# A change to a kernel

A Trainium2 kernel in raw Bass. Each change is traced through the code before it is run; then its result is given, and at the end why.

## The inputs

From the reference program:

~~~python
kernel_name = 'mk_rec_standalone_d1_rec_r8_511c1a'
~~~

The reference program's inputs, by name, type and shape:

~~~text
r_x_dense: float32 [512, 13]
r_x_sparse: int32 [512, 26]
L0_rec_emb_tables: float32 [26, 6250, 64]
L0_rec_w1: float32 [2002, 2002]
L0_rec_b1: float32 [2002]
L0_rec_w2: float32 [2002, 1]
L0_rec_b2: float32 [1]
~~~

## The kernel

This version passes the check below. Lines that stand in the diff are not repeated here, as marked.

~~~python
from contextlib import ExitStack
import concourse.bass as bass
from concourse import mybir
ALU = mybir.AluOpType
ACT = mybir.ActivationFunctionType
AX = mybir.AxisListType
F32 = mybir.dt.float32
F32R = mybir.dt.float32r
I32 = mybir.dt.int32
U32 = mybir.dt.uint32
P = 128
BATCH, DENSE, FIELDS, VOCAB, K = 512, 13, 26, 6250, 64
PAIRS = FIELDS * (FIELDS - 1) // 2
HID = DENSE + FIELDS * K + PAIRS
BT = BATCH // P
ZT = FIELDS // 2
ROWS_G = FIELDS * FIELDS
HALF = FIELDS // 2
BLOCK_A = [9, 9, 7]
INNER = [n * HALF for n in BLOCK_A]
IT = len(BLOCK_A)
DENSE_AT = 96
NT = ZT + IT
KROWS = [P] * ZT + INNER[:-1] + [DENSE_AT + DENSE + 1]
CHUNKS = [[(0, 502), (502, 500)], [(1002, 500), (1502, 500)]]
HALF_AT = [0, 1002]
HALF_W = [1002, 1000]
HW = max(HALF_W)
RAW = 5
HL = 5
GROUPS = P // 4
PER_BANK = 4
# ... lines 33 to 97 stand in the diff
            return ctx.enter_context(nc.sbuf_tensor(name, shape, dt))
        def sem(name):
            return ctx.enter_context(nc.semaphore(name))
        x_idx = sb("x_idx", [P, BT, FIELDS], I32)
        field_base = sb("field_base", [P, BT, FIELDS], I32)
        wrap = sb("wrap", [P, BT, FIELDS], F32)
        wrapped = sb("wrapped", [P, BT, FIELDS], F32)
        clamped = sb("clamped", [P, BT, FIELDS], F32)
        row_idx = sb("row_idx", [P, BT, FIELDS], U32)
        w_row_idx = sb("w_row_idx", [P, IT], U32)
        dense = sb("dense", [P, BT, DENSE + 1], F32)
        ones = sb("ones", [P, P], F32)
        ident = sb("ident", [P, P], F32)
# ... lines 111 to 117 stand in the diff
        w_in = sb("w_in", [P, IT, HID], F32)
        w_hi = sb("w_hi", [P, HL, HW], F32R)
        w_lo = sb("w_lo", [P, HL, HW], F32R)
        w2_all = sb("w2_all", [P, HID], F32)
        b2_all = sb("b2_all", [P, 1], F32)
        parts = sb("parts", [P, BT, 4], F32)
        logit = sb("logit", [P, BT], F32)
        result = sb("result", [P, BT], F32)
        bank = [ctx.enter_context(nc.psum_tensor(f"bank{n}", [P, 512], F32)) for n in range(8)]
        idx_landed = sem("idx_landed")
# ... lines 128 to 134 stand in the diff
        ones_ready = sem("ones_ready")
        ident_ready = sem("ident_ready")
        et_pad_ready = sem("et_pad_ready")
        x_in_zero = sem("x_in_zero")
        w_in_zero = sem("w_in_zero")
        dense_ones = sem("dense_ones")
        w_in_landed = sem("w_in_landed")
        e_landed = [sem(f"e_landed{t}") for t in range(ZT)]
        w_landed = [sem(f"w_landed{n}") for n in range(RAW)]
        dense_transposed = sem("dense_transposed")
        dense_copied = sem("dense_copied")
        e_transposed = sem("e_transposed")
        et0_ready = sem("et0_ready")
        et1_ready = sem("et1_ready")
        x_hi_ready = sem("x_hi_ready")
        x_split = sem("x_split")
        w_hi_ready = sem("w_hi_ready")
        w_split = sem("w_split")
# ... lines 153 to 189 stand in the diff
            return ET[64 * r:64 * r + 64, :, :, 2 * t + f].rearrange("k g s -> k s g")
        def gram_view(src, s):
            v = src[32 * s:32 * s + FIELDS, 0:PER_BANK * 4 * FIELDS]
            return v.rearrange("i (g s j) -> i g s j", g=PER_BANK, s=4)[:, :, s, :]
# ... lines 194 to 254 stand in the diff
            sp.wait_ge(out_stored, 16)
        @block.gpsimd
        def _(pool):
            nc.gpsimd.iota(field_base[:], [[0, BT], [VOCAB, FIELDS]], base=0, channel_multiplier=0)\
              .then_inc(base_ready, 1)
            nc.gpsimd.memset(ones[:], 1.0).then_inc(ones_ready, 1)
            pool.wait_ge(ones_ready, 1)
            nc.gpsimd.affine_select(out=ident[:], in_=ones[:], compare_op=ALU.is_equal, fill=0.0, base=0,
                                    pattern=[[-1, P]], channel_multiplier=1).then_inc(ident_ready, 1)
            pool.wait_ge(idx_ready, 1)
            for pair in range(2):
                for t in range(ZT):
                    if pair == 1:
                        pool.wait_ge(e_transposed, transposed_count(0, t))
                    for r in range(2):
                        for f in range(2):
                            at = row_idx[:, 2 * pair + r, 2 * t + f:2 * t + f + 1]
# ... lines 272 to 340 stand in the diff
            dve.wait_ge(idx_step, 1)
            nc.vector.tensor_tensor(wrapped[:], x_idx[:], wrap[:], ALU.add).then_inc(idx_step, 1)
            dve.wait_ge(idx_step, 2)
            nc.vector.tensor_scalar(clamped[:], wrapped[:], 0.0, float(VOCAB - 1), ALU.max, ALU.min)\
              .then_inc(idx_step, 1)
# ... lines 346 to 405 stand in the diff
            pe.wait_ge(ident_ready, 1)
            pe.wait_ge(dense_landed, 16)
            pe.wait_ge(dense_ones, 1)
# ... lines 409 to 462 stand in the diff
                    for m, (x, w) in enumerate(((xh, hi), (xh, lo), (xl, hi))):
                        for q, (at, width) in enumerate(CHUNKS[h]):
                            cols = slice(at - HALF_AT[h], at - HALF_AT[h] + width)
# ... lines 466 to 472 stand in the diff
    from concourse.bass_utils import run_bass_kernel_spmd
    triu = {}
    for i in range(FIELDS):
        for j in range(i + 1, FIELDS):
            triu[i, j] = DENSE + FIELDS * K + len(triu)
    w_rows = np.zeros((P, IT), np.uint32)
    a0 = 0
    for m, n in enumerate(BLOCK_A):
        for a in range(n):
            for d in range(HALF):
                i, j = divmod((FIELDS + 1) * (a0 + a) + d + 1, FIELDS)
                w_rows[a * HALF + d, m] = triu[min(i, j), max(i, j)]
        a0 += n
    arrays = {
        "x_dense": np.ascontiguousarray(r_x_dense), "x_sparse": np.ascontiguousarray(r_x_sparse),
        "emb": np.ascontiguousarray(L0_rec_emb_tables), "w1": np.ascontiguousarray(L0_rec_w1),
        "b1": np.ascontiguousarray(L0_rec_b1), "w2": np.ascontiguousarray(L0_rec_w2),
        "b2": np.ascontiguousarray(L0_rec_b2), "w_rows": w_rows,
    }
    nc = bacc.Bacc("TRN2", target_bir_lowering=False, num_devices=1)
# ... lines 493 to 498 stand in the diff
~~~

## The check

Each version is built for the chip and then run in the instruction-level simulator with its race detector on. The run must end, and the outputs must be finite and agree with the reference within bounds. A version can fail by a data race, a semaphore race, a deadlock, NaN or inf, wrong values, a read of memory that it has not written, or a refusal by the build. The simulator fills memory that was never written with NaN and refuses most reads of bytes that still belong to an earlier tile. The race detector takes semaphore waits and drains, with what follows from them, as order. Queue order serves between TensorE's matmuls and transposes, except in the row-tile case below; on another engine it does not order a compute instruction's write after an earlier compute instruction's read, whatever the distance. It also counts as data races, when nothing orders them, two engines on one PSUM bank and 32-partition quadrant, reads included; two matmuls from different row tiles of one tiling mode into one bank and quadrant; and two Pool instructions in which different Q7 cores both read or both write the same 16 partitions, the cores being counted from each operand's start partition. A wait on an engine's compute instruction covers its earlier compute instructions. Most reads of SBUF or PSUM bytes last written under another tensor's name are refused, padding included.

## Change 1, to the kernel above

~~~diff
--- before.py
+++ after.py
@@ -33,65 +33,88 @@
 ROUNDS = GROUPS // PER_BANK
 AUX = 6
 LEAD = 3
+WARM = 16
 FETCH = 7
-PIECES = ([(0, t, h) for t in range(NT) for h in (0, 1)] + [(1, t, 1) for t in range(NT)]
-          + [(2, t, 0) for t in range(NT)])
-CELLS = {(0, 0): [(0, 0), (1, 4)], (0, 1): [(0, 2)],
-         (1, 1): [(1, 0), (2, 4), (3, 2)],
-         (2, 0): [(2, 0), (3, 4)]}
+PIECES = ([(0, t, h) for t in range(ZT) for h in (0, 1)]
+          + [(0, t, h) for h in (1, 0) for t in range(ZT, NT)]
+          + [(1, t, 1) for t in range(NT)] + [(2, t, 0) for t in range(NT)])
+PIECE = {key: n for n, key in enumerate(PIECES)}
+CELLS = {(0, 0): {0: 0, 1: 4}, (0, 1): {0: 2},
+         (1, 1): {1: 0, 2: 4, 3: 2},
+         (2, 0): {2: 0, 3: 4}}
+RINGED = [n for n, (ph, t, h) in enumerate(PIECES) if t < ZT]
+def products(ph, t):
+    return [("product", PIECE[ph, t, h], bt) for h in ((0, 1) if ph == 0 else (2 - ph,)) for bt in CELLS[ph, h]]
+def inner_products(ph, h, bt):
+    return [("product", PIECE[ph, t, h], bt) for t in range(ZT, NT)]
+def mixed(a, b):
+    out = []
+    for n in range(max(len(a), len(b))):
+        out += a[n:n + 1] + b[n:n + 1]
+    return out
 def make_steps():
-    steps = []
-    piece = {key: n for n, key in enumerate(PIECES)}
-    def products(ph, t):
-        out = []
-        for h in ((0, 1) if ph == 0 else (2 - ph,)):
-            out += [("product", piece[ph, t, h], c) for c in range(len(CELLS[ph, h]))]
-        return out
-    def with_gram(parts, pair, rounds):
-        out = []
-        for n, part in enumerate(parts):
-            out.append(part)
-            if n < len(rounds):
-                out.append(("gram", pair, rounds[n]))
-        return out
-    steps += [("transpose", 0, 0), ("transpose", 0, 1)]
-    for t in range(ZT - 2):
-        steps += products(0, t) + [("transpose", 0, t + 2)]
-    steps += with_gram(products(0, ZT - 2) + products(0, ZT - 1), 0, range(6))
-    steps += [("gram", 0, 6), ("gram", 0, 7), ("bounce", 0), ("transpose", 1, 0)]
-    steps += [("inner", 0, m) for m in range(IT)]
-    for m in range(IT):
-        steps += products(0, ZT + m) + [("transpose", 1, 1 + m)]
-    for t in range(9):
-        steps += products(1, t) + [("transpose", 1, t + 4)]
-    steps += with_gram([s for t in (9, 10, 11) for s in products(1, t)], 1, range(ROUNDS))
-    steps += [("bounce", 1)] + products(1, 12) + [("inner", 1, m) for m in range(IT)]
-    for m in range(IT):
-        steps += products(1, ZT + m)
-    for t in range(NT):
-        steps += products(2, t)
+    def gram(bt):
+        return [("gram", bt, rnd) for rnd in range(ROUNDS)]
+    todo = [("transpose", 0, 0)]
+    for t in range(ZT - 1):
+        p = products(0, t)
+        todo += p[:-1] + [("transpose", 0, t + 1)] + p[-1:]
+    p = products(0, ZT - 1)
+    todo += p[:1] + gram(0) + [("bounce", 0)] + p[1:] + gram(1)
+    todo += [("bounce", 1), ("constants",), ("inner", 0)]
+    todo += mixed(inner_products(0, 1, 0) + inner_products(0, 0, 0), [("transpose", 1, t) for t in range(4)])
+    todo += [("inner", 1)] + mixed(inner_products(0, 0, 1), [("transpose", 1, t) for t in (4, 5)])
+    for t in range(7):
+        p = products(1, t)
+        todo += p[:-1] + [("transpose", 1, t + 6)] + p[-1:]
+    p = [s for t in range(7, ZT) for s in products(1, t)]
+    todo += mixed(p[:8], gram(2)) + [("bounce", 2)] + mixed(p[8:16], gram(3)) + [("bounce", 3), ("inner", 2)] + p[16:]
+    todo += inner_products(1, 1, 1) + inner_products(1, 1, 2) + [("inner", 3)] + inner_products(1, 1, 3)
+    todo += [s for t in range(NT) for s in products(2, t)]
+    steps, begun, split, loaded = [], 0, 0, 0
+    left = [len(CELLS[ph, h]) for ph, t, h in PIECES]
+    bounced = False
+    for step in todo:
+        if step[0] == "product":
+            begun = max(begun, step[1])
+        while True:
+            if (split < min(begun + LEAD, len(PIECES) - 1) + 1 and (split < HL or left[split - HL] == 0)
+                    and (bounced or split not in INNER_FIRST)
+                    and (split not in RINGED or RINGED.index(split) < loaded)):
+                steps.append(("split", split))
+                split += 1
+            elif (loaded < len(RINGED) and RINGED[loaded] <= begun + FETCH
+                  and (loaded < RAW or RINGED[loaded - RAW] < split)):
+                steps.append(("load", loaded))
+                loaded += 1
+            else:
+                break
+        steps.append(step)
+        if step[0] == "product":
+            left[step[1]] -= 1
+        bounced = bounced or step[0] == "bounce"
     return steps
+INNER_FIRST = [n for n, (ph, t, h) in enumerate(PIECES) if ph == 0 and t >= ZT]
 STEPS = make_steps()
-SPLITS = [(s[1], s[2] + (ZT if s[0] == "inner" else 0)) for s in STEPS if s[0] in ("transpose", "inner")]
 PRODUCTS = [s[1:] for s in STEPS if s[0] == "product"]
-LAST_CELL = {n: len(CELLS[ph, h]) for n, (ph, t, h) in enumerate(PIECES)}
-def split_count(pair, t):
-    return SPLITS.index((pair, t)) + 1
+TRANSPOSES = [s[1:] for s in STEPS if s[0] == "transpose"]
+SPLITS = [s for s in STEPS if s[0] in ("transpose", "inner")]
+GRAMS = [s[1:] for s in STEPS if s[0] == "gram"]
+AUX_USES = [[s for s in STEPS if s[0] in ("transpose", "gram") and s[2] % 2 == b] for b in range(2)]
+COMPLETE = {}
+for _k, (_n, _bt) in enumerate(PRODUCTS):
+    if PIECES[_n][1] == NT - 1:
+        COMPLETE[_k] = (PIECES[_n][0], CELLS[PIECES[_n][0], PIECES[_n][2]][_bt])
+DRAINS = list(COMPLETE.values())
+def split_count(bt, t):
+    return SPLITS.index(("transpose", bt // 2, t) if t < ZT else ("inner", bt)) + 1
 def transposed_count(pair, t):
-    return [s for s in STEPS if s[0] == "transpose"].index(("transpose", pair, t)) + 1
-def products_through(n, cell=None):
-    return PRODUCTS.index((n, LAST_CELL[n] - 1 if cell is None else cell)) + 1
-def aux_before(step):
-    uses = {0: [("dense",)], 1: []}
-    for s in STEPS:
-        if s == step:
-            break
-        if s[0] == "transpose":
-            uses[s[2] % 2].append(s)
-        if s[0] == "gram":
-            uses[0].append(s)
-            uses[1].append(s)
-    return uses
+    return TRANSPOSES.index((pair, t)) + 1
+def gram_count(bt, rnd, b=None):
+    through = GRAMS[:GRAMS.index((bt, rnd)) + 1]
+    return len([g for g in through if b is None or g[1] % 2 == b])
+def products_through(n):
+    return max(k for k, p in enumerate(PRODUCTS) if p[0] == n) + 1
 def build(nc, x_dense, x_sparse, emb, w1, b1, w2, b2, w_rows, out, gram_dram):
     with ExitStack() as ctx:
         def sb(name, shape, dt):
@@ -111,7 +134,7 @@
         E = sb("E", [P, ZT, 2, 2, K], F32)
         ET = sb("ET", [P, GROUPS, 4, 32], F32)
         G = sb("G", [P, FIELDS, P], F32)
-        x_in = sb("x_in", [P, 2, IT, 2 * P], F32)
+        x_in = sb("x_in", [P, BT, IT, P], F32)
         x_hi = sb("x_hi", [P, NT, BATCH], F32R)
         x_lo = sb("x_lo", [P, NT, BATCH], F32R)
         w_raw = sb("w_raw", [P, RAW, HW], F32)
@@ -128,7 +151,7 @@
         base_ready = sem("base_ready")
         idx_step = sem("idx_step")
         idx_ready = sem("idx_ready")
-        small_landed = sem("small_landed")
+        w_row_idx_landed = sem("w_row_idx_landed")
         bias_landed = sem("bias_landed")
         consts_landed = sem("consts_landed")
         dense_landed = sem("dense_landed")
@@ -153,37 +176,28 @@
         products_done = sem("products_done")
         drained = sem("drained")
         gram_done = sem("gram_done")
-        g0_copied = sem("g0_copied")
-        g1_copied = sem("g1_copied")
+        g_copied = [sem(f"g_copied{b}") for b in range(2)]
         g_stored = sem("g_stored")
         x_in_landed = sem("x_in_landed")
         logit_ready = sem("logit_ready")
         result_ready = sem("result_ready")
         out_stored = sem("out_stored")
         emb_rows = emb.rearrange("f v k -> (f v) k")
-        gram_store = [gram_dram[pair].rearrange("(i j) b -> i j b", i=FIELDS) for pair in range(2)]
         z_rows = w1[DENSE:DENSE + FIELDS * K, :].rearrange("(t p) n -> t p n", p=P)
-        ring = {}
-        for n, (ph, t, h) in enumerate(PIECES):
-            if t < ZT:
-                ring[n] = len(ring)
         def w_source(n):
             ph, t, h = PIECES[n]
             if t < ZT:
-                return w_raw[0:P, ring[n] % RAW, 0:HALF_W[h]]
+                return w_raw[0:P, RINGED.index(n) % RAW, 0:HALF_W[h]]
             return w_in[0:KROWS[t], t - ZT, HALF_AT[h]:HALF_AT[h] + HALF_W[h]]
         def w_parts(n):
             ph, t, h = PIECES[n]
             return (w_hi[0:KROWS[t], n % HL, 0:HALF_W[h]], w_lo[0:KROWS[t], n % HL, 0:HALF_W[h]])
         def x_parts(pair, t):
             b = slice(2 * pair * P, (2 * pair + 2) * P)
-            return x_hi[0:KROWS[t], t, b], x_lo[0:KROWS[t], t, b]
-        def wait_w(eng, n):
-            if PIECES[n][1] < ZT:
-                eng.wait_ge(w_landed[ring[n] % RAW], 16 * (ring[n] // RAW + 1))
-            else:
-                eng.wait_ge(w_in_landed, 16 * IT)
-                eng.wait_ge(bias_landed, 32)
+            return x_hi[:, t, b], x_lo[:, t, b]
+        def x_inner_parts(bt):
+            b = slice(bt * P, (bt + 1) * P)
+            return x_hi[:, ZT:NT, b], x_lo[:, ZT:NT, b]
         def et_view(src, r, f):
             return src[64 * f:64 * f + 64, r * P:(r + 1) * P].rearrange("k (s g) -> k s g", s=4)
         def et_place(r, t, f):
@@ -194,61 +208,46 @@
         def gram_place(r, s, rnd):
             v = G[32 * r:32 * r + FIELDS, :, 32 * s + PER_BANK * rnd:32 * s + PER_BANK * (rnd + 1)]
             return v.rearrange("i j g -> i g j")
-        first_use = {}
-        last_use = {}
-        for k, (n, c) in enumerate(PRODUCTS):
-            ph, t, h = PIECES[n]
-            bt, b0 = CELLS[ph, h][c]
-            if t == 0:
-                first_use[k] = (ph, b0)
-            if t == NT - 1:
-                last_use[k] = (ph, b0)
-        drain_order = [last_use[k] for k in sorted(last_use)]
         block = ctx.enter_context(nc.Block())
         @block.sync
         def _(sp):
             sp.dma_start(x_idx[:], x_sparse.rearrange("(p t) f -> p t f", t=BT)).then_inc(idx_landed, 16)
-            def load(n):
-                if n not in ring:
-                    return
-                ph, t, h = PIECES[n]
-                if ring[n] >= RAW:
-                    before = next(m for m in ring if ring[m] == ring[n] - RAW)
-                    sp.wait_ge(w_split, before + 1)
-                sp.dma_start(w_source(n), z_rows[t, :, HALF_AT[h]:HALF_AT[h] + HALF_W[h]])\
-                  .then_inc(w_landed[ring[n] % RAW], 16)
-            for n in range(FETCH):
-                load(n)
-                if n == 1:
-                    sp.wait_ge(w_in_zero, 1)
-                    last = NT - 1 - ZT
-                    sp.dma_start(w_in[DENSE_AT:DENSE_AT + DENSE, last, :], w1[0:DENSE, :])\
-                      .then_inc(bias_landed, 16)
-                    sp.dma_start(w_in[DENSE_AT + DENSE:DENSE_AT + DENSE + 1, last, :],
-                                 b1.rearrange("(a n) -> a n", a=1)).then_inc(bias_landed, 16)
             for step in STEPS:
-                if step[0] == "product" and step[2] == 0 and step[1] + FETCH < len(PIECES):
-                    load(step[1] + FETCH)
+                if step[0] == "load":
+                    m = step[1]
+                    ph, t, h = PIECES[RINGED[m]]
+                    if m == 2:
+                        sp.wait_ge(e_landed[0], 64)
+                    if m >= RAW:
+                        sp.wait_ge(w_split, RINGED[m - RAW] + 1)
+                    sp.dma_start(w_source(RINGED[m]), z_rows[t, :, HALF_AT[h]:HALF_AT[h] + HALF_W[h]])\
+                      .then_inc(w_landed[m % RAW], 16)
+                    if m == RAW - 1:
+                        sp.wait_ge(w_in_zero, 1)
+                        sp.dma_start(w_in[DENSE_AT:DENSE_AT + DENSE, IT - 1, :], w1[0:DENSE, :])\
+                          .then_inc(bias_landed, 16)
+                        sp.dma_start(w_in[DENSE_AT + DENSE:DENSE_AT + DENSE + 1, IT - 1, :],
+                                     b1.rearrange("(a n) -> a n", a=1)).then_inc(bias_landed, 16)
+                if step[0] == "constants":
+                    sp.dma_start(w2_all[:], w2.rearrange("n o -> (o n)").partition_broadcast(P))\
+                      .then_inc(consts_landed, 16)
+                    sp.dma_start(b2_all[:], b2.partition_broadcast(P)).then_inc(consts_landed, 16)
                 if step[0] == "bounce":
-                    pair = step[1]
-                    sp.wait_ge(g0_copied, ROUNDS * (pair + 1))
-                    sp.wait_ge(g1_copied, ROUNDS * (pair + 1))
-                    for r in range(2):
-                        sp.dma_start(gram_store[pair][:, :, r * P:(r + 1) * P], G[32 * r:32 * r + FIELDS])\
-                          .then_inc(g_stored, 16)
-                    sp.wait_ge(g_stored, 32 * (pair + 1))
-                    sp.wait_ge(x_in_zero, 1)
+                    bt = step[1]
+                    r = bt % 2
+                    for b in range(2):
+                        sp.wait_ge(g_copied[b], gram_count(bt, ROUNDS - 1, b))
+                    sp.dma_start(gram_dram[bt].rearrange("(i j) b -> i j b", i=FIELDS), G[32 * r:32 * r + FIELDS])\
+                      .then_inc(g_stored, 16)
+                    sp.wait_ge(g_stored, 16 * (bt + 1))
+                    if bt == 0:
+                        sp.wait_ge(x_in_zero, 2)
                     a0 = 0
-                    for m in range(IT):
-                        n = BLOCK_A[m]
-                        lo = (FIELDS + 1) * a0 + 1
-                        rows = gram_dram[pair, lo:lo + n * (FIELDS + 1), :] if m < IT - 1 else None
-                        if rows is None:
-                            lead = gram_dram[pair, lo - 1:lo - 1 + n * (FIELDS + 1), :]
-                            src = lead.rearrange("(a d) b -> a d b", a=n)[:, 1:1 + HALF, :]
-                        else:
-                            src = rows.rearrange("(a d) b -> a d b", a=n)[:, 0:HALF, :]
-                        sp.dma_start(x_in[0:INNER[m], pair, m, :], src).then_inc(x_in_landed, 16)
+                    for m, n in enumerate(BLOCK_A):
+                        flat = gram_dram[bt, (FIELDS + 1) * a0:(FIELDS + 1) * (a0 + n), :]
+                        sp.dma_start(x_in[0:INNER[m], bt, m, :],
+                                     flat.rearrange("(a d) b -> a d b", a=n)[:, 1:1 + HALF, :])\
+                          .then_inc(x_in_landed, 16)
                         a0 += n
             sp.wait_ge(result_ready, 1)
             sp.dma_start(out.rearrange("(p t) o -> p (t o)", t=BT), result[:]).then_inc(out_stored, 16)
@@ -272,69 +271,65 @@
                             nc.gpsimd.indirect_dma_start(
                                 out=E[:, t, r, f, :], out_offset=None, in_=emb_rows,
                                 in_offset=bass.IndirectOffsetOnAxis(ap=at, axis=0)).then_inc(e_landed[t], 16)
-                    if pair == 0 and t == ZT // 2:
-                        pool.wait_ge(small_landed, 16)
-                        pool.wait_ge(w_in_zero, 1)
-                        for m in range(IT):
-                            nc.gpsimd.indirect_dma_start(
-                                out=w_in[0:INNER[m], m, :], out_offset=None, in_=w1,
-                                in_offset=bass.IndirectOffsetOnAxis(ap=w_row_idx[0:INNER[m], m:m + 1], axis=0))\
-                              .then_inc(w_in_landed, 16)
+                if pair == 0:
+                    pool.wait_ge(w_row_idx_landed, 16)
+                    pool.wait_ge(w_in_zero, 1)
+                    for m in range(IT):
+                        nc.gpsimd.indirect_dma_start(
+                            out=w_in[0:INNER[m], m, :], out_offset=None, in_=w1,
+                            in_offset=bass.IndirectOffsetOnAxis(ap=w_row_idx[0:INNER[m], m:m + 1], axis=0))\
+                          .then_inc(w_in_landed, 16)
         @block.scalar
         def _(act):
-            act.dma_start(dense[:, :, 0:DENSE], x_dense.rearrange("(p t) d -> p t d", t=BT),
-                          ).then_inc(dense_landed, 16)
-            act.dma_start(w_row_idx[:], w_rows).then_inc(small_landed, 16)
-            act.dma_start(w2_all[:], w2.rearrange("n o -> (o n)").partition_broadcast(P)).then_inc(consts_landed, 16)
-            act.dma_start(b2_all[:], b2.partition_broadcast(P)).then_inc(consts_landed, 16)
-            def split_w(n):
-                wait_w(act, n)
-                if n >= HL:
-                    act.wait_ge(products_done, products_through(n - HL))
-                nc.scalar.copy(w_parts(n)[0], w_source(n)).then_inc(w_hi_ready, 1)
-            for n in range(LEAD):
-                split_w(n)
+            act.dma_start(dense[:, :, 0:DENSE], x_dense.rearrange("(p t) d -> p t d", t=BT))\
+               .then_inc(dense_landed, 16)
+            act.dma_start(w_row_idx[:], w_rows).then_inc(w_row_idx_landed, 16)
             act.wait_ge(dense_transposed, 1)
             act.wait_ge(x_in_zero, 1)
             nc.scalar.copy(x_in[DENSE_AT:DENSE_AT + DENSE + 1, :, IT - 1, :],
-                           bank[AUX][0:DENSE + 1, :].rearrange("p (a b) -> p a b", a=2)).then_inc(dense_copied, 1)
-            nx = ntr = ngr = 0
+                           bank[AUX][0:DENSE + 1, :].rearrange("p (a b) -> p a b", a=BT)).then_inc(dense_copied, 1)
             for step in STEPS:
-                if step[0] == "product" and step[2] == 0 and step[1] + LEAD < len(PIECES):
-                    split_w(step[1] + LEAD)
+                if step[0] == "split":
+                    n = step[1]
+                    if PIECES[n][1] < ZT:
+                        m = RINGED.index(n)
+                        act.wait_ge(w_landed[m % RAW], 16 * (m // RAW + 1))
+                    else:
+                        act.wait_ge(w_in_landed, 16 * IT)
+                        act.wait_ge(bias_landed, 32)
+                    if n >= HL:
+                        act.wait_ge(products_done, products_through(n - HL))
+                    nc.scalar.copy(w_parts(n)[0], w_source(n)).then_inc(w_hi_ready, 1)
                 if step[0] == "transpose":
                     pair, t = step[1:]
                     src = bank[AUX + t % 2]
-                    ntr += 1
-                    act.wait_ge(e_transposed, ntr)
-                    if pair == 1 and t == 0:
-                        act.wait_ge(gram_done, ROUNDS)
+                    act.wait_ge(e_transposed, transposed_count(pair, t))
+                    nc.scalar.copy(x_parts(pair, t)[0], src[:, 0:2 * P]).then_inc(x_hi_ready, 1)
+                    if pair == 1:
+                        act.wait_ge(gram_done, gram_count(1, ROUNDS - 1))
                     for f in range(2):
-                        nc.scalar.copy(et_place(0, t, f), et_view(src, 0, f)).then_inc(et0_ready, 1)
-                    nc.scalar.copy(x_parts(pair, t)[0], src[:, 0:2 * P]).then_inc(x_hi_ready, 1)
-                if step[0] == "gram":
-                    ngr += 1
-                    act.wait_ge(gram_done, ngr)
-                    if step[2] == 0 and step[1] == 1:
-                        act.wait_ge(g_stored, 32)
+                        last = nc.scalar.copy(et_place(0, t, f), et_view(src, 0, f))
+                    last.then_inc(et0_ready, 1)
+                if step[0] == "gram" and step[2] % 2 == 0:
+                    bt, rnd = step[1:]
+                    act.wait_ge(gram_done, gram_count(bt, rnd))
+                    if bt >= 2:
+                        act.wait_ge(g_stored, 16 * (bt - 1))
                     for s in range(4):
-                        last = nc.scalar.copy(gram_place(0, s, step[2]), gram_view(bank[AUX], s))
-                    last.then_inc(g0_copied, 1)
+                        last = nc.scalar.copy(gram_place(bt % 2, s, rnd), gram_view(bank[AUX + rnd % 2], s))
+                    last.then_inc(g_copied[rnd % 2], 1)
                 if step[0] == "inner":
-                    pair, m = step[1:]
-                    act.wait_ge(x_in_landed, 16 * IT * (pair + 1))
-                    if m == IT - 1:
+                    bt = step[1]
+                    act.wait_ge(x_in_landed, 16 * IT * (bt + 1))
+                    act.wait_ge(x_in_zero, 2)
+                    if bt == 0:
                         act.wait_ge(dense_copied, 1)
-                    nc.scalar.copy(x_parts(pair, ZT + m)[0], x_in[0:KROWS[ZT + m], pair, m, :])\
-                      .then_inc(x_hi_ready, 1)
+                    nc.scalar.copy(x_inner_parts(bt)[0], x_in[:, bt, :, :]).then_inc(x_hi_ready, 1)
             act.wait_ge(logit_ready, 1)
             act.wait_ge(consts_landed, 32)
             nc.scalar.activation(result[:], logit[:], ACT.Sigmoid, bias=b2_all[:, 0:1]).then_inc(result_ready, 1)
         @block.vector
         def _(dve):
-            nc.vector.memset(x_in[64:P, :, IT - 1, :], 0.0).then_inc(x_in_zero, 1)
-            nc.vector.memset(w_in[64:P, IT - 1, :], 0.0).then_inc(w_in_zero, 1)
-            nc.vector.memset(ET[:, :, :, FIELDS:32], 0.0).then_inc(et_pad_ready, 1)
             nc.vector.memset(dense[:, :, DENSE:DENSE + 1], 1.0).then_inc(dense_ones, 1)
             dve.wait_ge(idx_landed, 16)
             nc.vector.tensor_scalar(wrap[:], x_idx[:], 0.0, float(VOCAB), ALU.is_lt, ALU.mult).then_inc(idx_step, 1)
@@ -346,60 +341,54 @@
             dve.wait_ge(idx_step, 3)
             dve.wait_ge(base_ready, 1)
             nc.vector.tensor_tensor(row_idx[:], clamped[:], field_base[:], ALU.add).then_inc(idx_ready, 1)
-            def split_w(n):
-                dve.wait_ge(w_hi_ready, n + 1)
-                hi, lo = w_parts(n)
-                nc.vector.tensor_tensor(lo, w_source(n), hi.bitcast(F32), ALU.subtract).then_inc(w_split, 1)
-            def drain(k):
-                n, c = PRODUCTS[k]
-                ph, t, h = PIECES[n]
-                bt, b0 = CELLS[ph, h][c]
-                dve.wait_ge(products_done, k + 1)
-                for q, (at, width) in enumerate(CHUNKS[h]):
-                    nc.vector.scalar_tensor_tensor(
-                        out=bank[b0 + q][:, 0:width], in0=bank[b0 + q][:, 0:width], scalar=0.0,
-                        in1=w2_all[:, at:at + width], op0=ALU.max, op1=ALU.mult,
-                        accum_out=parts[:, bt, 2 * h + q:2 * h + q + 1]).then_inc(drained, 1)
-            for n in range(LEAD):
-                split_w(n)
-            nx = ngr = k = 0
+            nc.vector.memset(x_in[64:P, :, IT - 1, :], 0.0).then_inc(x_in_zero, 1)
+            nc.vector.memset(x_in[96:P, :, 0:IT - 1, :], 0.0).then_inc(x_in_zero, 1)
+            nc.vector.memset(w_in[64:P, IT - 1, :], 0.0).then_inc(w_in_zero, 1)
+            nc.vector.memset(ET[:, :, :, FIELDS:32], 0.0).then_inc(et_pad_ready, 1)
             for step in STEPS:
-                if step[0] == "product":
-                    if step[2] == 0 and step[1] + LEAD < len(PIECES):
-                        split_w(step[1] + LEAD)
-                    if k in last_use:
-                        if k == min(last_use):
-                            dve.wait_ge(consts_landed, 32)
-                        drain(k)
-                    k += 1
+                if step[0] == "split":
+                    n = step[1]
+                    dve.wait_ge(w_hi_ready, n + 1)
+                    hi, lo = w_parts(n)
+                    nc.vector.tensor_tensor(lo, w_source(n), hi.bitcast(F32), ALU.subtract).then_inc(w_split, 1)
                 if step[0] == "transpose":
                     pair, t = step[1:]
-                    nx += 1
-                    dve.wait_ge(x_hi_ready, nx)
+                    dve.wait_ge(x_hi_ready, SPLITS.index(step) + 1)
+                    dve.wait_ge(et0_ready, transposed_count(pair, t))
                     hi, lo = x_parts(pair, t)
                     nc.vector.tensor_tensor(lo, bank[AUX + t % 2][:, 0:2 * P], hi.bitcast(F32), ALU.subtract)\
                       .then_inc(x_split, 1)
-                    if pair == 1 and t == 0:
-                        dve.wait_ge(gram_done, ROUNDS)
+                    if pair == 1:
+                        dve.wait_ge(gram_done, gram_count(1, ROUNDS - 1))
                     for f in range(2):
-                        nc.vector.tensor_copy(et_place(1, t, f), et_view(bank[AUX + t % 2], 1, f))\
-                          .then_inc(et1_ready, 1)
-                if step[0] == "gram":
-                    ngr += 1
-                    dve.wait_ge(gram_done, ngr)
-                    if step[2] == 0 and step[1] == 1:
-                        dve.wait_ge(g_stored, 32)
+                        last = nc.vector.tensor_copy(et_place(1, t, f), et_view(bank[AUX + t % 2], 1, f))
+                    last.then_inc(et1_ready, 1)
+                if step[0] == "gram" and step[2] % 2 == 1:
+                    bt, rnd = step[1:]
+                    dve.wait_ge(gram_done, gram_count(bt, rnd))
+                    if bt >= 2:
+                        dve.wait_ge(g_stored, 16 * (bt - 1))
                     for s in range(4):
-                        last = nc.vector.tensor_copy(gram_place(1, s, step[2]), gram_view(bank[AUX + 1], s))
-                    last.then_inc(g1_copied, 1)
+                        last = nc.vector.tensor_copy(gram_place(bt % 2, s, rnd), gram_view(bank[AUX + rnd % 2], s))
+                    last.then_inc(g_copied[rnd % 2], 1)
                 if step[0] == "inner":
-                    pair, m = step[1:]
-                    nx += 1
-                    dve.wait_ge(x_hi_ready, nx)
-                    hi, lo = x_parts(pair, ZT + m)
-                    nc.vector.tensor_tensor(lo, x_in[0:KROWS[ZT + m], pair, m, :], hi.bitcast(F32), ALU.subtract)\
+                    bt = step[1]
+                    dve.wait_ge(x_hi_ready, SPLITS.index(step) + 1)
+                    hi, lo = x_inner_parts(bt)
+                    nc.vector.tensor_tensor(lo, x_in[:, bt, :, :], hi.bitcast(F32), ALU.subtract)\
                       .then_inc(x_split, 1)
-            dve.wait_ge(drained, 2 * len(drain_order))
+                if step[0] == "product" and PIECES[step[1]][1] == NT - 1:
+                    n, bt = step[1:]
+                    ph, t, h = PIECES[n]
+                    if (ph, CELLS[ph, h][bt]) == DRAINS[0]:
+                        dve.wait_ge(consts_landed, 32)
+                    dve.wait_ge(products_done, PRODUCTS.index((n, bt)) + 1)
+                    for q, (at, width) in enumerate(CHUNKS[h]):
+                        cell = bank[CELLS[ph, h][bt] + q][:, 0:width]
+                        nc.vector.scalar_tensor_tensor(
+                            out=cell, in0=cell, scalar=0.0, in1=w2_all[:, at:at + width], op0=ALU.max,
+                            op1=ALU.mult, accum_out=parts[:, bt, 2 * h + q:2 * h + q + 1]).then_inc(drained, 1)
+            dve.wait_ge(drained, 2 * len(DRAINS))
             nc.vector.tensor_reduce(logit[:], parts[:], AX.X, ALU.add).then_inc(logit_ready, 1)
         @block.tensor
         def _(pe):
@@ -409,54 +398,49 @@
             for bt in range(BT):
                 last = nc.tensor.transpose(bank[AUX][0:DENSE + 1, bt * P:(bt + 1) * P], dense[:, bt, :], ident[:])
             last.then_inc(dense_transposed, 1)
-            seen = [0] * ZT
-            def wait_aux(step, b):
-                before = aux_before(step)[b]
-                if not before:
-                    return
-                s = before[-1]
-                if s[0] == "dense":
-                    pe.wait_ge(dense_copied, 1)
-                elif s[0] == "transpose":
-                    pe.wait_ge(et1_ready, 2 * transposed_count(s[1], s[2]))
+            for n in range(WARM):
+                nc.tensor.matmul(bank[0][:, 0:P], ident[:], ones[:], start=True, stop=True)
+            def wait_aux(step):
+                uses = AUX_USES[step[2] % 2]
+                n = uses.index(step)
+                if n == 0:
+                    if step[2] % 2 == 0:
+                        pe.wait_ge(dense_copied, 1)
+                elif uses[n - 1][0] == "transpose":
+                    pe.wait_ge(et1_ready, transposed_count(*uses[n - 1][1:]))
                 else:
-                    pe.wait_ge((g0_copied, g1_copied)[b], ROUNDS * s[1] + s[2] + 1)
-            k = 0
+                    pe.wait_ge(g_copied[step[2] % 2], gram_count(*uses[n - 1][1:], b=step[2] % 2))
             for step in STEPS:
                 if step[0] == "transpose":
                     pair, t = step[1:]
                     pe.wait_ge(e_landed[t], 64 * (pair + 1))
-                    wait_aux(step, t % 2)
-                    dst = bank[AUX + t % 2]
+                    wait_aux(step)
                     for r in range(2):
-                        last = nc.tensor.transpose(dst[:, r * P:(r + 1) * P],
+                        last = nc.tensor.transpose(bank[AUX + t % 2][:, r * P:(r + 1) * P],
                                                    E[:, t, r, :, :].rearrange("p f k -> p (f k)"), ident[:])
                     last.then_inc(e_transposed, 1)
                 if step[0] == "gram":
-                    pair, rnd = step[1:]
-                    wait_aux(step, 0)
-                    wait_aux(step, 1)
+                    bt, rnd = step[1:]
+                    r = bt % 2
+                    wait_aux(step)
                     if rnd == 0:
-                        pe.wait_ge(et0_ready, FIELDS * (pair + 1))
-                        pe.wait_ge(et1_ready, FIELDS * (pair + 1))
-                        if pair == 0:
+                        pe.wait_ge((et0_ready, et1_ready)[r], ZT * (bt // 2 + 1))
+                        if bt == 0:
                             pe.wait_ge(et_pad_ready, 1)
                     for q in range(PER_BANK):
-                        for r in range(2):
-                            e = ET[64 * r:64 * r + 64, PER_BANK * rnd + q]
-                            last = nc.tensor.matmul(
-                                bank[AUX + r][:, q * 4 * FIELDS:(q + 1) * 4 * FIELDS],
-                                e.rearrange("k s f -> k (s f)"), e[:, :, 0:FIELDS], start=True, stop=True)
+                        e = ET[64 * r:64 * r + 64, PER_BANK * rnd + q]
+                        last = nc.tensor.matmul(
+                            bank[AUX + rnd % 2][:, q * 4 * FIELDS:(q + 1) * 4 * FIELDS],
+                            e.rearrange("k s f -> k (s f)"), e[:, :, 0:FIELDS], start=True, stop=True)
                     last.then_inc(gram_done, 1)
                 if step[0] == "product":
-                    n, c = step[1:]
+                    n, bt = step[1:]
                     ph, t, h = PIECES[n]
-                    bt, b0 = CELLS[ph, h][c]
-                    if c == 0:
-                        pe.wait_ge(w_split, n + 1)
-                    pe.wait_ge(x_split, split_count(bt // 2, t))
+                    b0 = CELLS[ph, h][bt]
+                    pe.wait_ge(w_split, n + 1)
+                    pe.wait_ge(x_split, split_count(bt, t))
                     if t == 0 and ph > 0:
-                        pe.wait_ge(drained, 2 * (drain_order.index((ph - 1, b0)) + 1))
+                        pe.wait_ge(drained, 2 * (DRAINS.index((ph - 1, b0)) + 1))
                     hi, lo = w_parts(n)
                     xh = x_hi[0:KROWS[t], t, bt * P:(bt + 1) * P]
                     xl = x_lo[0:KROWS[t], t, bt * P:(bt + 1) * P]
@@ -466,7 +450,6 @@
                             last = nc.tensor.matmul(bank[b0 + q][:, 0:width], x, w[:, cols],
                                                     start=(t == 0 and m == 0), stop=(t == NT - 1 and m == 2))
                     last.then_inc(products_done, 1)
-                    k += 1
 def kernel(r_x_dense, r_x_sparse, L0_rec_emb_tables, L0_rec_w1, L0_rec_b1, L0_rec_w2, L0_rec_b2):
     import numpy as np
     import concourse.bacc as bacc
@@ -493,6 +476,6 @@
     args = [nc.dram_tensor(name, a.shape, mybir.dt.from_np(a.dtype), kind="ExternalInput").ap()
             for name, a in arrays.items()]
     out = nc.dram_tensor("out", (BATCH, 1), F32, kind="ExternalOutput").ap()
-    gram_dram = nc.dram_tensor("gram_dram", (2, ROWS_G, 2 * P), F32, kind="Internal").ap()
+    gram_dram = nc.dram_tensor("gram_dram", (BT, ROWS_G, P), F32, kind="Internal").ap()
     build(nc, *args, out, gram_dram)
     return run_bass_kernel_spmd(nc, [arrays], core_ids=[0]).results[0]["out"]
~~~

### Trace

1. Hunks in order.
 - Schedule: WARM=16, new PIECES and CELLS, RINGED, make_steps with explicit "split" and "load" steps, grams and inners per batch tile, and counting helpers.
 - Buffers: x_in becomes [P, BT, IT, P], the same 6144 bytes per partition. small_landed is renamed and g0_copied/g1_copied become a list.
 - Views: w_source uses RINGED, and x_inner_parts(bt) takes all 128 partitions of x_hi/x_lo[:, 13:16].
 - SP: loads, constants, and a bounce per bt that uses gram_dram, G, g_stored and x_in_landed.
 - Pool: the w_in gathers move after the pair-0 gathers.
 - ACT: follows "split" steps, and copies even gram rounds.
 - DVE: memsets move later, one on x_in is added, and it copies odd gram rounds.
 - PE: warm matmuls on bank 0, and grams into bank 6 + rnd % 2.
 - gram_dram becomes (BT, 676, 128).

2. Schedule, first trips. Can a product precede its split? At `("transpose", 0, 0)` begun is 0, so loads and splits alternate until split reaches 4. In ph 0, product 2t allows split 2t+3, which needs `left[2t-2] == 0`; that piece is already finished. Closed for the start.

3. Schedule, middle. Pieces 26 to 31 wait for `bounced`. After bounce 0, product (24, 1) has begun 24 and emits splits 26 and 27, since left[21] and left[22] are 0. Product 25 emits 28. Products 26, 27, 28 emit 29, 30, 31 with left[24], left[25], left[26] at 0. Piece 34 needs left[29] == 0, which holds only after the bt 1 product of 29; it is emitted before (30, 1). Product 32 then allows 35, since left[30] is 0. No product runs ahead of its split.

4. Schedule, last. Pieces 45 to 47 have three cells each. Split 50 needs left[45] == 0, true only after (45, bt 3), and product 50 comes later still. Every split and load waits on earlier steps only, so no cycle appears there. Pool's pair-1 gathers wait on pair-0 transposes, and load 2's `sp.wait_ge(e_landed[0], 64)` follows the x_idx transfer. No deadlock found.

5. Weight buffers. Load m reuses slot m % 5 after `w_split >= RINGED[m - RAW] + 1`; DVE's split waited on w_hi_ready, so ACT's read is covered too. Slot n % 5 of w_hi waits `products_through(n - HL)`. Each raw slot has its own semaphore. Closed.

6. Warm matmuls. They read ident and ones after `pe.wait_ge(ident_ready, 1)`; affine_select waited for ones_ready, so both are written. They write bank 0, and the first product there has start=True, also from TensorE over full rows. Closed.

7. Aux banks. Bank 6 holds the dense transpose, then even transposes; `dense_copied` guards the first. ACT copies hi and ET, then raises et0_ready once; DVE waits `et0_ready >= transposed_count` before reading the same bank, then raises et1_ready once. PE's next use waits et1_ready, so all three are serialised. Could a gram with r=1 follow one with r=0 into the same bank from another row tile? gram (1, 0) follows (0, 6) in bank 6, and waits `g_copied[0] >= 4`, which ACT raises only after gram_done. Ordered by semaphore.

8. ET and G. Pair 1 writes to ET wait gram_done >= 16, the end of gram 1. Gram bt 2 copies into G[0:26] wait `g_stored >= 16`; bt 3 copies wait 32. SP waits each g_stored before the next store, so those counts are unambiguous. A bounce waits for 4*(bt+1) on each g_copied, and ACT and DVE write disjoint columns. Closed.

9. x_in coverage. m 0 and 1: DMA writes rows 0 to 116, and the added memset covers 96 to 127. m 2: DMA 0 to 90, memset 64 to 127, dense 96 to 109. Bounce 0 waits `x_in_zero >= 2` before its writes. The read `x_in[:, bt, :, :]` finds every row written. Source rows 27*(a0+a)+1+d match w_rows; the last slice ends at 675 of 676. Closed.

10. x_in_landed. Each bounce issues three DMAs: `.then_inc(x_in_landed, 16)`, 48 per bt. ACT's inner step waits `act.wait_ge(x_in_landed, 16 * IT * (bt + 1))`, 48 for bt 0. Can increments from bt 1 meet that 48? The order is gram 0, bounce 0, two products, gram 1, bounce 1, constants, inner 0. After issuing bt 0's three DMAs, SP in bounce 1 waits g_copied at 8 each, stores, waits g_stored >= 32, then issues bt 1's three DMAs.

11. Does any of those waits imply bt 0's three DMAs landed? g_copied comes from ACT and DVE gram copies, which depend on gram_done, ET readiness and bank reuse. None waits x_in_landed, because inner 0 stands after gram 1 in ACT's stream. The splits between them wait on weights and products of pieces up to 25, not on x_in. So both groups raise one semaphore with no wait on x_in_landed between them: the detector may count bt 1's increments toward the 48. The Trainium skill's DMA page says completion is not FIFO per issuing engine, and that two DMAs in flight sharing a semaphore let a wait pass before the earlier has landed. A shared SP queue therefore does not close it.

12. The old order did close this: inner 0 stood before gram 1's copies on ACT, so bounce 1, through g0_copied, followed the wait for 48. The same fault recurs with bounce 2, gram 3, bounce 3, inner 2: the wait for 144 can be met by bt 3's increments. Inner 1's wait for 96 is sound, since bounce 1 is the last issued then, and bounce 2 depends on ACT's later et0 copies.

13. Drains. DRAINS follows product order, and DVE drains in that order; ph 1 and ph 2 starts wait for the right (ph-1, bank) drain. All 8 (bt, half) cells are drained, filling parts. Values agree if the ordering holds.

14. Weighing. No deadlock, shape or coverage fault was found. The one fault is the wait for 48 on x_in_landed, reachable by two unordered groups of DMA increments; it is structural, so it does not depend on timing. The ambiguous wait is met before the x_in read it guards. The forecast is a semaphore race.

Verdict before the run: it fails with a semaphore race (chance of passing: 8 in 100).

### Result

The version failed with a semaphore race.

~~~text
SemaphoreRace: SP (I-118) increments semaphore 148:x_in_landed from 48 to 64 and is not ordered after Activation (I-719)'s wait for it >= 48, which can be met by SP (I-109) (incremented it to 16), SP (I-110) (incremented it to 32), SP (I-111) (incremented it to 48) and also by SP (I-110) (incremented it to 32), SP (I-111) (incremented it to 48) and this update: on hardware the wait may pass after either.
~~~

## Trying a fix

Step 11 found it: I-109 to I-111 are bounce 0's three loads, I-118 is bounce 1's first, and I-719 is ACT's wait for 48 in inner 0. Step 12's wait for 144 has the same slip. Each batch tile needs its own landing semaphore.

~~~diff
--- before.py
+++ after.py
@@ -179,5 +179,5 @@
         g_copied = [sem(f"g_copied{b}") for b in range(2)]
         g_stored = sem("g_stored")
-        x_in_landed = sem("x_in_landed")
+        x_in_landed = [sem(f"x_in_landed{bt}") for bt in range(BT)]
         logit_ready = sem("logit_ready")
         result_ready = sem("result_ready")
@@ -248,5 +248,5 @@
                         sp.dma_start(x_in[0:INNER[m], bt, m, :],
                                      flat.rearrange("(a d) b -> a d b", a=n)[:, 1:1 + HALF, :])\
-                          .then_inc(x_in_landed, 16)
+                          .then_inc(x_in_landed[bt], 16)
                         a0 += n
             sp.wait_ge(result_ready, 1)
@@ -321,5 +321,5 @@
                 if step[0] == "inner":
                     bt = step[1]
-                    act.wait_ge(x_in_landed, 16 * IT * (bt + 1))
+                    act.wait_ge(x_in_landed[bt], 16 * IT)
                     act.wait_ge(x_in_zero, 2)
                     if bt == 0:
~~~

Each semaphore now receives exactly three increments of 16, and its single wait for 48 needs all three loads of that batch tile, so another tile cannot fill the count. Bounce 1 and bounce 3 may still run ahead of the inner steps. Three more semaphores are allocated, which should fit. The remaining risk is a later fault that the early stop hid; the aux banks, G and the drains appear ordered when recounted. Chance of passing: 86 in 100.

The patched version passed the check.

The run confirms the repair under the race detector, for bounce 3 and inner 2 as well as for bounce 1 and inner 0; the patched version was not run on a chip. The patch cures the fault. It gives up no printed overlap and no part of the change, because bounce 1 and bounce 3 may still issue their loads before inner 0 and inner 2. Its cost is three more semaphores.

## Why change 1 failed

Among DMAs' equal increments on one semaphore, one that a wait did not count is harmless only when it is ordered after that wait or after the increments that the wait counted. The rule that DMAs in flight on one semaphore can satisfy a wait early is on the Trainium skill's DMA page. Before the change, inner 0 stood ahead of pair 1's gram copies on ACT, so bounce 1 followed the wait.

The trace in hindsight. Steps 10 and 11 decided the case.

Step 11 has one false number: "products of pieces up to 25". The splits emitted between bounce 0 and bounce 1 are 26, 27 and 28, and `products_through(n - HL)` makes them wait on pieces 21, 22 and 23. The conclusion stands.

Step 12's second instance, inner 2's wait for 144 against bounce 3, follows from the code in the same way; the failing run stopped before it.

The pass also shows that the check finds no fault in the weight slots, the aux banks or the x_in coverage.

To carry over. When a change reorders steps so that a second group of DMAs is issued before the wait on the first, check whether they share a semaphore and whether anything the issuer waits on follows that first wait or the landing of the whole first group. If they share one and nothing does, a cumulative count short of the total of both groups cannot show which group landed.
